# A change to a kernel

A Trainium2 kernel in Tile for eight cores. Each change is traced through the code before it is run; then its result is given, and at the end why.

## The kernel

This version passes the check below.

~~~python
import numpy as np
import ml_dtypes
from concourse import mybir, bass
from concourse.libnrt import PhysicalAddress, get_dma_mask_from_physical, logical_to_physical_core_id
BF = mybir.dt.bfloat16
F32 = mybir.dt.float32
AF = mybir.ActivationFunctionType
OP = mybir.AluOpType
ET = mybir.EngineType
I32 = mybir.dt.int32
MAGIC = float(0x5F3759DF)
EPS = 1e-5
def input_shard_spec():
    return {"L0_attn_x": (("core_a", "core_b"), "hbm", None)}
def _consts():
    s = np.arange(128)[:, None]
    t = np.arange(128)[None, :]
    tri = (-1.0 / 16.0) * ((s <= t).astype(np.float32) - (s <= 63))
    causal = (s <= t).astype(np.float32)
    hi = (np.arange(128) > 63) * (-1.0 / 16.0)
    lo = (np.arange(128) <= 63) * (-1.0 / 16.0)
    cols = np.zeros((128, 4, 10), np.float32)
    for j in range(4):
        for c in range(4):
            if j == c:
                cols[:, j, c] += hi
            if j == c + 1:
                cols[:, j, c] += lo
            if j < c:
                cols[:, j, 4 + c] += hi + lo
            if j == c:
                cols[:, j, 4 + c] += lo
    cols[:, :, 8] = cols[:, :, 2] + cols[:, :, 3]
    cols[:, :, 9] = cols[:, :, 1] + cols[:, :, 8]
    return np.concatenate([tri, causal, cols.reshape(128, 40)], axis=1).astype(ml_dtypes.bfloat16)
SEQ = """
v1 T1 z0 v1e xnT1 v0 sp0 z1 v0e* v3 sp1 k1 v3e* tabE v2 pb1 v2e* k0 Ei1 pb0 q0 Ei0 kp1 fgmm E0 q1 kp0 kT1 fg
E1 kT0 g00 kTe1* kTe0 qp0 tabS S0 S1 S2 qg0 L1 amm0 qp1 la1 g10 am00* L2 S3 am01 am00p la2 sg10 amm1 L3 sg00
la3 g11 L4 g01 am10 send sg11 qg1 oA0 am11 sg01 oB0 tabA oA1 oC0 oB1 osb0 sqb0 osa0 oC1 sqa1 osa1 sqa0 osb1
sqb1 pm0 sqa2 osa2 pm1 rr0 osb2 rr1 R0 sqb3 osb3 xid0 sqb2 xid1 og0 R1 sqa3 pm2 og1 rr2 wo0 wo1 st0 xid2 R2
osa3 rs0 pm3 fill1 norm0 rr3 og2 tr0 R3 x2T0* xid3 st1 P0 wo2 og3 PT0 rs1* tabG ph00 st2 ph01 wo3 norm1 rs2*
gelu00 tr1 fill1 x2T1 gelu01 norm2 P1 Q00 st3 PT1 tr2 ph11 x2T2* Q01 rs3* gelu11 P2 ph10 QT0 PT2 V20 norm3 Q11
y0 ph20 gelu10 ph21 tr3 gelu21 Q10 x2T3 gelu20 P3 QT1 Q21 PT3* V21 Q20 y1 ph30 QT2 ph31 gelu30 V22 y2* gelu31
Q30 Q31 fill1 QT3* V23 y3
"""
def _phys(lg, node):
    return logical_to_physical_core_id(lg, node, trn_type="TRN2")
def kernel(tc, ins, outs):
    nc = tc.nc
    x_d, out_d = ins["L0_attn_x"], outs[0]
    W = {k.replace("L0_attn_", "").replace("L0_ffn_", "f_"): v for k, v in ins.items()}
    cm_d = nc.inline_tensor(_consts(), name="cmain")
    V, S, P, T = nc.vector, nc.scalar, nc.gpsimd, nc.tensor
    with tc.tile_pool(name="c", bufs=1) as cp, tc.psum_pool(name="ps", bufs=8) as pp:
        def sb(shape, dt, name):
            return cp.tile(shape, dt, name=name)
        def ps(shape, dt, name):
            return pp.tile(shape, dt, name=name, tag="ps")
        hin = sb([128, 2, 128], BF, "hin")
        every = [sb([128, 8, 256], BF, f"every{q}") for q in range(4)]
        scr = sb([128, 512], BF, "scr")
        V.memset(scr[:], 0.0)
        V.memset(hin[:], 0.0)
        xt = [sb([128, 2, 256], BF, f"x{h}") for h in range(2)]
        xv = x_d[:, :, :].rearrange("b (h c p) f -> h p (b c) f", h=2, p=128)
        nc.sync.dma_start(out=xt[0][:], in_=xv[0])
        nc.scalar.dma_start(out=xt[1][:], in_=xv[1])
        identt = sb([128, 128], BF, "ident")
        P.memset(identt[:], 0.0)
        P.affine_select(out=identt[:], in_=identt[:], compare_op=OP.not_equal, fill=1.0, base=0, pattern=[[-1, 128]], channel_multiplier=1)
        ident = identt[:]
        cm = sb([128, 296], BF, "cm")
        tri, causal = cm[:, 0:128], cm[:, 128:256]
        cols = cm[:, 256:296].rearrange("p (j e) -> p j e", j=4)
        def kload(key, n, k, eng):
            t = sb([128, k, n], BF, "w_" + key)
            eng.dma_start(out=t[:], in_=W[key][:, :].rearrange("(a p) n -> p a n", p=128))
            return t
        w1 = kload("gk_w1", 16, 2, nc.gpsimd)
        w2 = sb([16, 256], BF, "w2")
        nc.gpsimd.dma_start(out=w2[:], in_=W["gk_w2"][:, :])
        b2g = sb([1, 256], BF, "b2g")
        nc.sync.dma_start(out=b2g[:], in_=W["gk_b2"][:].rearrange("(o n) -> o n", o=1))
        wv = kload("Wv", 512, 2, nc.sync)
        wk = kload("Wk", 256, 2, nc.sync)
        nc.sync.dma_start(out=cm[:], in_=cm_d[:, :])
        wq = kload("Wq", 256, 2, nc.sync)
        wg = kload("Wg", 512, 2, nc.sync)
        wo0 = kload("Wo", 256, 4, nc.sync)
        gw = sb([128, 1], BF, "gw")
        nc.sync.dma_start(out=gw[:], in_=W["g_norm_w"][:].rearrange("(p o) -> p o", o=1))
        u1 = sb([128, 2, 128], BF, "u1")
        V.memset(u1[:], 0.0)
        v1b = sb([128, 1024], BF, "v1b")
        V.memset(v1b[64:128, :], 0.0)
        u2 = sb([128, 8, 128], BF, "u2")
        V.memset(u2[:], 0.0)
        v2 = sb([128, 256], BF, "v2")
        V.memset(v2[64:128, :], 0.0)
        nc.sync.dma_start(out=u1[:, :, 0:64], in_=W["f_U1"][:, :].rearrange("(a p) n -> p a n", p=128))
        nc.sync.dma_start(out=v1b[0:64, :], in_=W["f_V1"][:, :])
        nc.sync.dma_start(out=v1b[64:65, :], in_=W["f_b1"][:].rearrange("(o n) -> o n", o=1))
        nc.sync.dma_start(out=u2[:, :, 0:64], in_=W["f_U2"][:, :].rearrange("(a p) n -> p a n", p=128))
        nc.sync.dma_start(out=v2[0:64, :], in_=W["f_V2"][:, :])
        nc.sync.dma_start(out=v2[64:65, :], in_=W["f_b2"][:].rearrange("(o n) -> o n", o=1))
        ones = sb([1, 128], BF, "ones")
        P.memset(ones[:], 1.0)
        mhalf = sb([128, 2], F32, "mhalf")
        P.memset(mhalf[:], -0.5)
        lneight = sb([128, 1], F32, "lneight")
        P.memset(lneight[:], float(np.log(0.125)))
        epst = sb([128, 1], F32, "epst")
        P.memset(epst[:], EPS)
        o128 = sb([128, 1], BF, "o128")
        P.memset(o128[:], 1.0 / 128.0)
        dum = sb([1, 2], F32, "dum")
        P.memset(dum[:], 1.0)
        dumo = sb([1, 2], F32, "dumo")
        asb = [[sb([128, 2, 2, 128], BF, f"asb{h}{r}") for r in range(2)] for h in range(2)]
        def lateP():
            for h in range(2):
                for r in range(2):
                    P.memset(asb[h][r][:], 0.0)
        wo = sb([128, 4, 256], BF, "wo")
        def table(f):
            S.activation(dumo[:], dum[:], f)
        def stats(src, nm):
            st = sb([128, 2, 6], F32, f"st{nm}")
            mv = sb([128, 2, 2], F32, f"mv{nm}")
            for c in range(2):
                V.bn_stats(st[:, c, :], src[:, c, :])
            for c in range(2):
                V.bn_aggr(mv[:, c, :], st[:, c, :])
            return mv
        def rstd(mv, nm, pool):
            rs = sb([128, 2], F32, f"rs{nm}")
            if pool:
                ve = sb([128, 2], F32, f"ve{nm}")
                P.tensor_scalar(ve[:], mv[:, :, 1], EPS, None, OP.add)
                P.tensor_tensor(rs[:], ve[:], mhalf[:], OP.pow)
            else:
                S.activation(rs[:], mv[:, :, 1], AF.Abs_reciprocal_sqrt, bias=epst[:, 0:1])
            return rs
        def norm(src, mv, rs, nm):
            xn = sb([128, 2, 256], BF, f"xn{nm}")
            for c in range(2):
                V.tensor_scalar(xn[:, c, :], src[:, c, :], mv[:, c, 0:1], rs[:, c:c + 1], OP.subtract, OP.mult)
            return xn
        def transp(xn, nm):
            pt = ps([128, 2, 256], BF, f"pt{nm}")
            for c in range(2):
                for k in range(2):
                    T.transpose(pt[:, k, c * 128:(c + 1) * 128], xn[:, c, k * 128:(k + 1) * 128], ident)
            return pt
        xnT = sb([128, 2, 512], BF, "xnT")
        n = [sb([128, 2, 256], BF, f"n{h}") for h in range(2)]
        with tc.collective(replica_groups=[list(range(8))], shared_outs=[hin[:]] + [e[:] for e in every], sems=5) as cc, tc.manual_schedule():
            table(AF.Abs_reciprocal_sqrt)
            warm = ps([128, 512], F32, "warm")
            def fill(k):
                for _ in range(k):
                    T.matmul(warm[:], scr[:, 0:128], scr[:], start=True, stop=True)
            fill(6)
            st = [sb([128, 2, 6], F32, f"sta{h}") for h in range(2)]
            mva = [sb([128, 2, 2], F32, f"mva{h}") for h in range(2)]
            xna = [sb([128, 2, 256], BF, f"xna{h}") for h in range(2)]
            rsa = {}
            def bst(h, c):
                V.bn_stats(st[h][:, c, :], xt[h][:, c, :])
            def agg(h):
                for c in range(2):
                    V.bn_aggr(mva[h][:, c, :], st[h][:, c, :])
            def nrm(h):
                for c in range(2):
                    V.tensor_scalar(xna[h][:, c, :], xt[h][:, c, :], mva[h][:, c, 0:1], rsa[h][:, c:c + 1], OP.subtract, OP.mult)
            pw1 = ps([16, 2, 128], BF, "pw1")
            for k in range(2):
                T.transpose(pw1[:, k, :], w1[:, k, :], ident)
            w1T = sb([16, 2, 128], BF, "w1T")
            S.copy(w1T[:], pw1[:])
            fill(1)
            pw12 = ps([128, 2, 256], F32, "pw12")
            for k in range(2):
                T.matmul(pw12[:, k, :], w1T[:, k, :], w2[:], start=True, stop=True)
            w12 = sb([128, 2, 256], BF, "w12")
            pzs = [ps([128, 2, 256], F32, f"pz{hf}") for hf in range(2)]
            bst(0, 0)
            bst(0, 1)
            agg(0)
            rsa[0] = rstd(mva[0], "a0", False)
            S.copy(w12[:], pw12[:])
            bst(1, 0)
            nrm(0)
            bst(1, 1)
            agg(1)
            rsa[1] = rstd(mva[1], "a1", False)
            table(AF.Softplus)
            ptA = transp(xna[0], "a0")
            V.tensor_copy(xnT[:, :, 0:256], ptA[:])
            nrm(1)
            for hf in range(2):
                T.matmul(pzs[hf][:], ones[:], b2g[:].unsqueeze(1).to_broadcast([1, 2, 256]), start=True, stop=False, skip_group_check=True)
            fill(1)
            lateP()
            P.tensor_scalar(wo[:], wo0[:], gw[:, 0:1], 1.0, OP.mult, OP.mult)
            def zmm(hf):
                for c in range(2):
                    cs = slice(hf * 256 + c * 128, hf * 256 + c * 128 + 128)
                    for k in range(2):
                        T.matmul(pzs[hf][:, c, :], xnT[:, k, cs], w12[:, k, :], start=False, stop=(k == 1), skip_group_check=True)
            def sp(hf):
                S.activation(n[hf][:], pzs[hf][:], AF.Softplus, scale=-1.0)
            vs = [sb([128, 512], BF, f"vtok{c}") for c in range(4)]
            pv, pk, pb, pq, pg, pkT = {}, {}, {}, {}, {}, {}
            fgp = []
            def vmm(c):
                pv[c] = ps([128, 512], F32, f"pv{c}")
                for k in range(2):
                    T.matmul(pv[c][:], xnT[:, k, c * 128:(c + 1) * 128], wv[:, k, :], start=(k == 0), stop=(k == 1))
            def vev(c, eng):
                (S.copy if eng == "ACT" else V.tensor_copy)(vs[c][:], pv[c][:])
            def proj(dst, w, hf, nm):
                dst[hf] = ps([128, 2, 256], F32, f"{nm}{hf}")
                for i in range(2):
                    for k in range(2):
                        T.matmul(dst[hf][:, i, :], w[:, k, i * 128:i * 128 + 128], xnT[:, k, hf * 256:hf * 256 + 256], start=(k == 0), stop=(k == 1))
            def pbmm(hf):
                pb[hf] = ps([128, 2, 256], F32, f"pb{hf}")
                for i in range(2):
                    for c in range(2):
                        T.matmul(pb[hf][:, i, c * 128:(c + 1) * 128], n[hf][:, c, i * 128:i * 128 + 128], tri, start=True, stop=True)
            def fgmm():
                fgp.append(ps([128, 2, 10], F32, "fgp"))
                for i in range(2):
                    for c in range(4):
                        T.matmul(fgp[0][:, i, :], n[c // 2][:, c % 2, i * 128:i * 128 + 128], cols[:, c, :], start=(c == 0), stop=(c == 3))
            Ei = [sb([128, 2, 256], F32, f"Ei{i}") for i in range(2)]
            E = [sb([128, 2, 256], F32, f"E{i}") for i in range(2)]
            kp = [sb([128, 2, 256], BF, f"kp{i}") for i in range(2)]
            qp = [sb([128, 2, 256], BF, f"qp{i}") for i in range(2)]
            qg = [sb([128, 2, 256], BF, f"qg{i}") for i in range(2)]
            kT = [sb([128, 2, 2, 128], BF, f"kT{i}") for i in range(2)]
            fg = sb([128, 2, 10], F32, "fg")
            sg = [[sb([128, 2, 256], BF, f"sg{h}{par}") for par in range(2)] for h in range(2)]
            def kTmm(hf):
                pkT[hf] = ps([128, 2, 2, 128], BF, f"pkT{hf}")
                for i in range(2):
                    for c in range(2):
                        T.transpose(pkT[hf][:, c, i, :], kp[hf][:, i, c * 128:(c + 1) * 128], ident)
            pS = {}
            def Smm(c):
                if c % 2 == 0:
                    pS[c // 2] = ps([128, 2, 2, 128], F32, f"pS{c // 2}")
                for i in range(2):
                    for par in range(2):
                        h = 2 * i + par
                        T.matmul(pS[c // 2][par * 64:par * 64 + 64, c % 2, i, :], kT[c // 2][:, c % 2, i, par * 64:par * 64 + 64],
                                 vs[c][:, h * 128:(h + 1) * 128], start=(c % 2 == 0 and i == 0), stop=False, skip_group_check=True)
            L = [None] + [sb([128, 2, 128], BF, f"L{c}") for c in range(1, 5)]
            def lacc(c):
                T.matmul(pS[c // 2][:, c % 2], ident, L[c][:], start=False, stop=True, skip_group_check=True)
            def lmul(c):
                V.tensor_tensor(L[c + 1][:], pS[c // 2][:, c % 2], fg[:, :, c:c + 1].to_broadcast([128, 2, 128]), OP.mult)
            def sendL():
                for arm in tc.SwitchCoreId([ET.Pool], n=128):
                    lg, node = arm.logical, arm.node_id_4
                    r = lg % 8
                    me = arm.pa.phys
                    if r % 2 == 0:
                        dst = _phys(lg + 1, node)
                        pa = PhysicalAddress.from_phys(dst)
                        cc.remote_dma(hin[:], L[4][:], remote_sem=cc.sems[4], pid=pa.pnc, routing_id=pa.rid,
                                      dma_engine_mask=get_dma_mask_from_physical(me, dst))
                    else:
                        m = get_dma_mask_from_physical(_phys(lg - 1, node), me)
                        cc.wait_entry_barrier(synchronizes=[hin[:]])
                        cc.wait_inc(cc.sems[4], bin(m).count("1"), acquire=[hin[:]])
            def qgstep(hf):
                v4 = lambda t: t[:].rearrange("p r (c t) -> p r c t", c=2)
                P.tensor_tensor(v4(qg[hf]), v4(qp[hf]), fg[:, :, 4 + 2 * hf:6 + 2 * hf].unsqueeze(3).to_broadcast([128, 2, 2, 128]), OP.mult)
            def gmm(hf, par):
                pg[hf, par] = ps([128, 2, 256], F32, f"pg{hf}{par}")
                for i in range(2):
                    h = 2 * i + par
                    for k in range(2):
                        T.matmul(pg[hf, par][:, i, :], wg[:, k, h * 128:(h + 1) * 128], xnT[:, k, hf * 256:hf * 256 + 256], start=(k == 0), stop=(k == 1))
            cmask = causal.bitcast(mybir.dt.uint16)
            pA = {}
            def aview(t):
                return t[:].rearrange("p c r t -> p (c r) t")
            def amm(hf):
                pa_ = [ps([128, 2, 2, 128], F32, f"pA{hf}{par}") for par in range(2)]
                for c in range(2):
                    cs = slice(c * 128, (c + 1) * 128)
                    for pr_ in range(2):
                        for par in range(2):
                            rr = slice(par * 64, par * 64 + 64)
                            T.matmul(pa_[par][:, c, pr_, :], kp[hf][rr, pr_, cs], qp[hf][rr, pr_, cs], start=True, stop=True)
                for par in range(2):
                    pA[hf, par] = pa_[par]
            def amask(hf, par):
                V.copy_predicated(aview(asb[hf][par]), cmask.unsqueeze(1).to_broadcast([128, 4, 128]), aview(pA[hf, par]))
            arw = {}
            def araw(hf, par):
                t = arw[hf, par] = sb([128, 2, 2, 128], BF, f"araw{hf}{par}")
                S.copy(t[:], pA[hf, par][:])
            def apool(hf, par):
                t = arw[hf, par]
                P.tensor_tensor(aview(asb[hf][par]), aview(t), causal.unsqueeze(1).to_broadcast([128, 4, 128]), OP.mult)
            O = {}
            def oA(hf):
                O[hf] = [ps([128, 2, 2, 128], F32, f"O{hf}{par}") for par in range(2)]
                for par in range(2):
                    for c in range(2):
                        for pr_ in range(2):
                            h = 2 * pr_ + par
                            T.matmul(O[hf][par][:, pr_, c, :], vs[2 * hf + c][:, h * 128:(h + 1) * 128], asb[hf][par][:, c, pr_, :],
                                     start=(c == 0 and pr_ == 0), stop=False, skip_group_check=True)
            def oB(hf):
                for c in range(2):
                    g = 2 * hf + c
                    if g:
                        for pr_ in range(2):
                            for par in range(2):
                                rr = slice(par * 64, par * 64 + 64)
                                T.matmul(O[hf][par][:, pr_, c, :], L[g][rr, pr_, :], qp[hf][rr, pr_, c * 128:(c + 1) * 128],
                                         start=False, stop=False, skip_group_check=True)
            def oC(hf):
                for pr_ in range(2):
                    for par in range(2):
                        rr = slice(par * 64, par * 64 + 64)
                        T.matmul(O[hf][par][:, pr_], hin[rr, pr_, :], qg[hf][rr, pr_, :],
                                 start=False, stop=True, skip_group_check=True)
            def send(q, y):
                ov = out_d[:, :, :].rearrange("b (h q p) f -> q p (b h) f", h=2, q=4, p=128)[q]
                for arm in tc.SwitchCoreId([ET.Pool, ET.SP], n=128):
                    lg, node = arm.logical, arm.node_id_4
                    r = lg % 8
                    me = arm.pa.phys
                    if r:
                        dst = _phys(lg - r, node)
                        pa = PhysicalAddress.from_phys(dst)
                        cc.remote_dma(every[q][:, r], y[:], remote_sem=cc.sems[q], pid=pa.pnc, routing_id=pa.rid,
                                      dma_engine_mask=get_dma_mask_from_physical(me, dst))
                    else:
                        tot = sum(bin(get_dma_mask_from_physical(_phys(lg + s, node), me)).count("1") for s in range(1, 8))
                        nc.sync.dma_start(out=ov[:, 0], in_=y[:])
                        cc.wait_entry_barrier(synchronizes=[every[q][:]])
                        cc.wait_inc(cc.sems[q], tot, acquire=[every[q][:]])
                        nc.sync.dma_start(out=ov[:, 1:8], in_=every[q][:, 1:8])
            sqt = [sb([128, 2, 2, 128], BF, f"sq{c}") for c in range(4)]
            ost = [sb([128, 2, 2, 128], BF, f"os{c}") for c in range(4)]
            rrt = [sb([128, 2, 2], BF, f"rr{c}") for c in range(4)]
            ogt = [sb([128, 2, 2, 128], BF, f"og{c}") for c in range(4)]
            st = [sb([128, 6], F32, f"stf{c}") for c in range(4)]
            mv = [sb([128, 2], F32, f"mvf{c}") for c in range(4)]
            ve = [sb([128, 1], F32, f"vef{c}") for c in range(4)]
            rs = [sb([128, 1], F32, f"rsf{c}") for c in range(4)]
            xn = [sb([128, 256], BF, f"xnf{c}") for c in range(4)]
            x2T = [sb([128, 2, 128], BF, f"x2T{c}") for c in range(4)]
            PT = [sb([128, 128], BF, f"PT{c}") for c in range(4)]
            hh = [sb([128, 8, 128], BF, f"hh{c}") for c in range(4)]
            QT = [sb([128, 128], BF, f"QT{c}") for c in range(4)]
            yt = [sb([128, 256], BF, f"y{c}") for c in range(4)]
            for c in range(4):
                for t in (PT[c], QT[c]):
                    P.memset(t[64:128, :], 0.0)
                    P.memset(t[64:65, :], 1.0)
            pm, R, pw, pt2, pP, ph, pQ = ({} for _ in range(7))
            f2 = lambda t: t.rearrange("p a r t -> p (a r t)")
            def sq(c, par):
                S.activation(sqt[c][:, par], O[c // 2][par][:, :, c % 2, :], AF.Square)
            def os(c, par):
                V.tensor_tensor(ost[c][:, par], O[c // 2][par][:, :, c % 2, :], sg[c // 2][par][:, :, (c % 2) * 128:(c % 2) * 128 + 128], OP.mult)
            def pmstep(c):
                pm[c] = ps([128, 2, 2], F32, f"pm{c}")
                for par in range(2):
                    for pr_ in range(2):
                        T.matmul(pm[c][:, par, pr_:pr_ + 1], sqt[c][:, par, pr_, :], o128[:], start=True, stop=True)
            def rrstep(c):
                S.activation(rrt[c][:], pm[c][:], AF.Abs_reciprocal_sqrt, bias=epst[:, 0:1])
            def Rstep(c):
                R[c] = ps([128, 2, 2, 128], F32, f"R{c}")
                for par in range(2):
                    for pr_ in range(2):
                        T.matmul(R[c][:, par, pr_, :], rrt[c][:, par, pr_:pr_ + 1].to_broadcast([128, 128]), ident, start=True, stop=True)
            def ogstep(c):
                V.tensor_tensor(f2(ogt[c][:]), f2(ost[c][:]), f2(R[c][:]), OP.mult)
            def xid(c):
                pw_ = ps([128, 512], F32, f"pw{c}")
                pw[c] = pw_[:, 0:256]
                pP[c] = pw_[:, 256:384]
                pQ[c] = pw_[:, 384:512]
                T.matmul(pw[c], ident, xt[c // 2][:, c % 2, :], start=True, stop=False, skip_group_check=True)
            def wostep(c):
                for h in range(4):
                    T.matmul(pw[c], ogt[c][:, h % 2, h // 2, :], wo[:, h, :], start=False, stop=(h == 3), skip_group_check=True)
            def stats2(c):
                V.bn_stats(st[c][:], pw[c])
                V.bn_aggr(mv[c][:], st[c][:])
            def rs2(c, ch):
                if not ch:
                    S.activation(rs[c][:], mv[c][:, 1:2], AF.Abs_reciprocal_sqrt, bias=epst[:, 0:1])
                else:
                    P.tensor_scalar(ve[c][:], mv[c][:, 1:2], EPS, None, OP.add)
                    P.tensor_tensor(rs[c][:], ve[c][:], mhalf[:, 0:1], OP.pow)
            def norm2(c):
                V.tensor_scalar(xn[c][:], pw[c], mv[c][:, 0:1], rs[c][:, 0:1], OP.subtract, OP.mult)
            def tr2(c):
                pt2[c] = ps([128, 2, 128], BF, f"pt2{c}")
                for k in range(2):
                    T.transpose(pt2[c][:, k, :], xn[c][:, k * 128:(k + 1) * 128], ident)
            def x2Tstep(c, ch):
                (S.copy if ch else V.tensor_copy)(x2T[c][:], pt2[c][:])
            def Pstep(c):
                for k in range(2):
                    T.matmul(pP[c], u1[:, k, :], x2T[c][:, k, :], start=False, stop=(k == 1), skip_group_check=True)
            def PTstep(c, ch):
                (V.tensor_copy if ch else S.copy)(PT[c][0:64, :], pP[c][0:64, :])
            def phstep(c, a):
                ph[c, a] = ps([128, 4, 128], F32, f"ph{c}{a}")
                for e in range(4):
                    j = 4 * a + e
                    T.matmul(ph[c, a][:, e, :], v1b[:, j * 128:(j + 1) * 128], PT[c][:], start=True, stop=True)
            def gelu(c, a):
                S.activation(hh[c][:, 4 * a:4 * a + 4, :], ph[c, a][:], AF.Gelu_apprx_tanh)
            def Qstep(c, a):
                for e in range(4):
                    j = 4 * a + e
                    T.matmul(pQ[c], u2[:, j, :], hh[c][:, j, :], start=False, stop=(j > 5), skip_group_check=True)
            def QTstep(c, ch):
                (S.copy if ch else V.tensor_copy)(QT[c][0:64, :], pQ[c][0:64, :])
            def V2step(c):
                T.matmul(pw[c], QT[c][:], v2[:], start=False, stop=True, skip_group_check=True)
            def ystep(c, ch):
                (V.tensor_copy if ch else S.copy)(yt[c][:], pw[c])
                send(c, yt[c])
            def T1step():
                pkT["a1"] = transp(xna[1], "a1")
            F = {"T1": lambda ch: T1step(), "xnT1": lambda ch: V.tensor_copy(xnT[:, :, 256:512], pkT["a1"][:]), "tabE": lambda ch: table(AF.Exp), "tabS": lambda ch: table(AF.Silu),
                 "tabA": lambda ch: table(AF.Abs_reciprocal_sqrt), "tabG": lambda ch: table(AF.Gelu_apprx_tanh),
                 "fgmm": lambda ch: fgmm(), "fg": lambda ch: S.activation(fg[:], fgp[0][:], AF.Exp),
                 "send": lambda ch: sendL()}
            for h in range(2):
                F[f"z{h}"] = lambda ch, h=h: zmm(h)
                F[f"sp{h}"] = lambda ch, h=h: sp(h)
                F[f"k{h}"] = lambda ch, h=h: proj(pk, wk, h, "pk")
                F[f"q{h}"] = lambda ch, h=h: proj(pq, wq, h, "pq")
                F[f"pb{h}"] = lambda ch, h=h: pbmm(h)
                F[f"Ei{h}"] = lambda ch, h=h: S.activation(Ei[h][:], pb[h][:], AF.Exp, scale=-1.0)
                F[f"E{h}"] = lambda ch, h=h: S.activation(E[h][:], pb[h][:], AF.Exp, bias=lneight[:, 0:1])
                F[f"kp{h}"] = lambda ch, h=h: V.tensor_tensor(kp[h][:], pk[h][:], Ei[h][:], OP.mult)
                F[f"qp{h}"] = lambda ch, h=h: V.tensor_tensor(qp[h][:], pq[h][:], E[h][:], OP.mult)
                F[f"kT{h}"] = lambda ch, h=h: kTmm(h)
                F[f"kTe{h}"] = lambda ch, h=h: (S.copy if ch else V.tensor_copy)(kT[h][:], pkT[h][:])
                F[f"amm{h}"] = lambda ch, h=h: amm(h)
                F[f"qg{h}"] = lambda ch, h=h: qgstep(h)
                F[f"oA{h}"] = lambda ch, h=h: oA(h)
                F[f"oB{h}"] = lambda ch, h=h: oB(h)
                F[f"oC{h}"] = lambda ch, h=h: oC(h)
                for par in range(2):
                    F[f"am{h}{par}"] = lambda ch, h=h, par=par: araw(h, par) if ch else amask(h, par)
                    F[f"am{h}{par}p"] = lambda ch, h=h, par=par: apool(h, par)
                    F[f"g{h}{par}"] = lambda ch, h=h, par=par: gmm(h, par)
                    F[f"sg{h}{par}"] = lambda ch, h=h, par=par: S.activation(sg[h][par][:], pg[h, par][:], AF.Silu)
            for c in range(4):
                F[f"v{c}"] = lambda ch, c=c: vmm(c)
                F[f"v{c}e"] = lambda ch, c=c: vev(c, "DVE" if ch else "ACT")
                F[f"S{c}"] = lambda ch, c=c: Smm(c)
                F[f"la{c}"] = lambda ch, c=c: lacc(c)
                F[f"L{c + 1}"] = lambda ch, c=c: lmul(c)
                F[f"sqa{c}"] = lambda ch, c=c: sq(c, 0)
                F[f"sqb{c}"] = lambda ch, c=c: sq(c, 1)
                F[f"osa{c}"] = lambda ch, c=c: os(c, 1)
                F[f"osb{c}"] = lambda ch, c=c: os(c, 0)
                F[f"pm{c}"] = lambda ch, c=c: pmstep(c)
                F[f"rr{c}"] = lambda ch, c=c: rrstep(c)
                F[f"R{c}"] = lambda ch, c=c: Rstep(c)
                F[f"xid{c}"] = lambda ch, c=c: xid(c)
                F[f"og{c}"] = lambda ch, c=c: ogstep(c)
                F[f"wo{c}"] = lambda ch, c=c: wostep(c)
                F[f"st{c}"] = lambda ch, c=c: stats2(c)
                F[f"rs{c}"] = lambda ch, c=c: rs2(c, ch)
                F[f"norm{c}"] = lambda ch, c=c: norm2(c)
                F[f"tr{c}"] = lambda ch, c=c: tr2(c)
                F[f"x2T{c}"] = lambda ch, c=c: x2Tstep(c, ch)
                F[f"P{c}"] = lambda ch, c=c: Pstep(c)
                F[f"PT{c}"] = lambda ch, c=c: PTstep(c, ch)
                for a in range(2):
                    F[f"ph{c}{a}"] = lambda ch, c=c, a=a: phstep(c, a)
                    F[f"gelu{c}{a}"] = lambda ch, c=c, a=a: gelu(c, a)
                    F[f"Q{c}{a}"] = lambda ch, c=c, a=a: Qstep(c, a)
                F[f"QT{c}"] = lambda ch, c=c: QTstep(c, ch)
                F[f"V2{c}"] = lambda ch, c=c: V2step(c)
                F[f"y{c}"] = lambda ch, c=c: ystep(c, ch)
            for w in SEQ.split():
                if w.startswith("fill"):
                    fill(int(w[4:]))
                else:
                    F[w.rstrip("*")](1 if w.endswith("*") else 0)
~~~

## The check

Each version is built for the chip and then run in the instruction-level simulator with its race detector on. The run must end, and the outputs must be finite and agree with the reference within bounds. A version can fail by a data race, a semaphore race, a deadlock, NaN or inf, wrong values, a read of memory that it has not written, or a refusal by the build. The simulator fills memory that was never written with NaN and refuses most reads of bytes that still belong to an earlier tile. Tile gives a tile its slot at its first write; tiles of one tag take their slots in the order in which the code first writes them, while other ready work may be reordered; a deadlock over slots is found when the kernel is built.

## Change 1, to the kernel above

~~~diff
--- before.py
+++ after.py
@@ -76,9 +76,9 @@
             t = sb([128, k, n], BF, "w_" + key)
             eng.dma_start(out=t[:], in_=W[key][:, :].rearrange("(a p) n -> p a n", p=128))
             return t
-        w1 = kload("gk_w1", 16, 2, nc.gpsimd)
+        w1 = kload("gk_w1", 16, 2, nc.sync)
         w2 = sb([16, 256], BF, "w2")
-        nc.gpsimd.dma_start(out=w2[:], in_=W["gk_w2"][:, :])
+        nc.sync.dma_start(out=w2[:], in_=W["gk_w2"][:, :])
         b2g = sb([1, 256], BF, "b2g")
         nc.sync.dma_start(out=b2g[:], in_=W["gk_b2"][:].rearrange("(o n) -> o n", o=1))
         wv = kload("Wv", 512, 2, nc.sync)
@@ -177,30 +177,33 @@
             for k in range(2):
                 T.transpose(pw1[:, k, :], w1[:, k, :], ident)
             w1T = sb([16, 2, 128], BF, "w1T")
-            S.copy(w1T[:], pw1[:])
+            nma = sb([128, 2], F32, "nma")
             fill(1)
-            pw12 = ps([128, 2, 256], F32, "pw12")
-            for k in range(2):
-                T.matmul(pw12[:, k, :], w1T[:, k, :], w2[:], start=True, stop=True)
             w12 = sb([128, 2, 256], BF, "w12")
             pzs = [ps([128, 2, 256], F32, f"pz{hf}") for hf in range(2)]
             bst(0, 0)
             bst(0, 1)
             agg(0)
             rsa[0] = rstd(mva[0], "a0", False)
-            S.copy(w12[:], pw12[:])
             bst(1, 0)
-            nrm(0)
+            V.scalar_tensor_tensor(nma[:], mva[0][:, :, 0], -1.0, rsa[0][:], OP.mult, OP.mult)
             bst(1, 1)
             agg(1)
+            S.copy(w1T[:], pw1[:])
+            pw12 = ps([128, 2, 256], F32, "pw12")
+            for k in range(2):
+                T.matmul(pw12[:, k, :], w1T[:, k, :], w2[:], start=True, stop=True)
+            S.activation(xna[0][:, 0, :], xt[0][:, 0, :], AF.Identity, bias=nma[:, 0:1], scale=rsa[0][:, 0:1])
+            S.activation(xna[0][:, 1, :], xt[0][:, 1, :], AF.Identity, bias=nma[:, 1:2], scale=rsa[0][:, 1:2])
             rsa[1] = rstd(mva[1], "a1", False)
+            S.copy(w12[:], pw12[:])
             table(AF.Softplus)
+            fill(1)
             ptA = transp(xna[0], "a0")
+            nrm(1)
             V.tensor_copy(xnT[:, :, 0:256], ptA[:])
-            nrm(1)
             for hf in range(2):
                 T.matmul(pzs[hf][:], ones[:], b2g[:].unsqueeze(1).to_broadcast([1, 2, 256]), start=True, stop=False, skip_group_check=True)
-            fill(1)
             lateP()
             P.tensor_scalar(wo[:], wo0[:], gw[:, 0:1], 1.0, OP.mult, OP.mult)
             def zmm(hf):
~~~

### Trace

1. Hunk by hunk.
   - `w1` and `w2` loads move from `nc.gpsimd` to `nc.sync`: SBUF `w_gk_w1` [128,2,16] and `w2` [16,256], both bf16.
   - New SBUF tile `nma` [128,2] F32.
   - `S.copy(w1T[:], pw1[:])`, the `pw12` tile and its two matmuls move after `agg(1)`; `pw1` and `pw12` are tag "ps", one bank each.
   - `nrm(0)` is removed. A `V.scalar_tensor_tensor` into `nma` and two `S.activation(... AF.Identity ...)` into `xna[0]` replace it.
   - `S.copy(w12...)` moves after `rsa[1]`.
   - `fill(1)` moves before `ptA`.
   - `nrm(1)` moves before the `xnT[:, :, 0:256]` copy.

2. DMA move. Is either load a cast or a transpose, which would bind it to one queue kind? The Trainium skill's DMA page says a cast needs the GpSimd path and a plain copy may use SP. The input dtypes are not printed. `b2g`, `wv` and `wk` of the same dict already go through `nc.sync` into bf16 tiles, so a lone float32 `gk_w1` or `gk_w2` is the only way to a refusal. The line that would settle it is absent. Descriptors for `w1`: 256 rows of 32 bytes, 16 engines, far below 65,535.

3. Readers of the loads: the `T.transpose(pw1...)` pair reads `w1`, and the `pw12` matmuls read `w2`. Both are tiles tracked for RAW, so the wait follows the new queue. SP has no earlier entry waiting on compute that depends on these: before them stands only `xt[0]`. Later SP entries for `u1`, `v1b`, `u2` and `v2` wait on V memsets, which are issued ahead of all statistics.

4. Queue orders under the manual schedule.
   - ACT: table, rstd a0, copy w1T, Identity c=0, Identity c=1, rstd a1, copy w12, table Softplus.
   - DVE: bst(0,0), bst(0,1), agg(0), bst(1,0), nma, bst(1,1), agg(1), nrm(1), copy of ptA.
   - PE: 6 fills, 2 transposes, 1 fill, 2 matmuls to pw12, 1 fill, 4 transposes to ptA, 2 bias matmuls.

   Can these lock? `nma` waits on rstd a0, which waits on agg(0): done earlier on DVE. The Identity pair waits on `nma`, which needs nothing later from ACT. rstd a1 waits on agg(1), behind `nma` only. pw12 waits on `w1T`, which is behind rstd a0. ptA waits on the Identity pair. nrm(1) waits on rstd a1, and the copy of ptA on PE. Every edge points backward, so no cycle forms.

5. PSUM slots of tag "ps", 8 banks, by first write: warm, pw1, pw12, ptA, pz0, pz1. `pzs` is created before `pw12`, but a slot is taken at first write, and the bias matmuls come after ptA. That is 6 tiles with no reuse. The old first-write order was the same: warm, pw1, pw12, ptA, pz0, pz1. Later tiles keep their rotation, and pw1 and pw12 are released by ACT copies that stand before Softplus. pv1 and its successors can therefore take banks without waiting on anything behind them.

6. Arithmetic of the new path. `nma = (mean * -1.0) * rstd`, with in0 `mva[0][:, :, 0]` as [128,2] at step 2 and in1 `rsa[0][:]` as [128,2]. The shapes agree. Both inputs are SBUF tiles starting at partition 0, so the differing-quadrant refusal does not arise. ACTIVATE gives func(scale*in + bias) = x*rstd - mean*rstd, equal to (x-mean)*rstd up to fp32 rounding before the bf16 write. Column c=0 uses `0:1` and c=1 uses `1:2`, in scale and bias alike. Bias and scale as [128,1] pointers are legal.

7. Table question: does Identity see a wrong set? The Trainium skill's ScalarE page lists identity and copy as filler in every set, and loads are placed by the compiler. No corruption follows.

8. Is all of `xna[0]` written before `transp`? The two activations write [:,0,:] and [:,1,:], the whole tile. `nrm(1)` writes all of `xna[1]`, read at `T1`. `xnT` columns 0:256 are written before `v1` reads 128:256; columns 256:512 still come from token `xnT1`, after `T1`.

9. `fill(1)` before ptA writes `warm` only; no engine reads that bank, so no bank pairing changes. `w12` is written after pw12's matmuls and read first by `z0` in SEQ, later on PE. The bias matmuls with `start=True` still precede `zmm`, on the same queue, so the bits of pz0 and pz1 are set as before. Collective semaphores and `sendL` are untouched. SBUF grows by 32 bytes per partition (8 bytes of data, padded).

10. Weighing: no fault found. The riskiest new access is ACT reading `nma` and `rsa[0]` as pointers; the `V.scalar_tensor_tensor(nma[:], ...)` line writes all of `nma` first, and the tracked RAW edge closes it. The remaining doubt is the unseen dtype of the two moved loads. The forecast is a pass.

Verdict before the run: it passes the check (chance of passing: 91 in 100).

### Result

The version passed the check.

## Why change 1 passed

A near version read memory that it had not written, or went out of bounds:

~~~text
concourse.bass_interp.WorkerFailure: Worker process crashed during simulation: 1 (exit code 1), 2 (exit code 1), 3 (exit code 1), 4 (exit code 1), 5 (exit code 1), 6 (exit code 1), 7 (exit code 1), 8 (exit code 1)
Worker 1 raised RuntimeError: Attempt to read data for sbuf tensor w1T_194 (id: 50) accessed memory that's uninitialized
(The other workers' errors are in this exception's `raised`, and on stderr.)
~~~

From that version to this one:

~~~diff
--- before.py
+++ after.py
@@ -180,7 +180,4 @@
             nma = sb([128, 2], F32, "nma")
             fill(1)
-            pw12 = ps([128, 2, 256], F32, "pw12")
-            for k in range(2):
-                T.matmul(pw12[:, k, :], w1T[:, k, :], w2[:], start=True, stop=True)
             w12 = sb([128, 2, 256], BF, "w12")
             pzs = [ps([128, 2, 256], F32, f"pz{hf}") for hf in range(2)]
@@ -194,4 +191,7 @@
             agg(1)
             S.copy(w1T[:], pw1[:])
+            pw12 = ps([128, 2, 256], F32, "pw12")
+            for k in range(2):
+                T.matmul(pw12[:, k, :], w1T[:, k, :], w2[:], start=True, stop=True)
             S.activation(xna[0][:, 0, :], xt[0][:, 0, :], AF.Identity, bias=nma[:, 0:1], scale=rsa[0][:, 0:1])
             S.activation(xna[0][:, 1, :], xt[0][:, 1, :], AF.Identity, bias=nma[:, 1:2], scale=rsa[0][:, 1:2])
~~~

The most fragile place is `w1T`. Its writer `S.copy(w1T[:], pw1[:])` now comes after `agg(1)`, so every reader has to be traced after it. Tile derives a RAW wait from the order in which the code records accesses: a read recorded before any write has no producer to wait for.

The near version has the copy in its new place but still traces `T.matmul(pw12[:, k, :], w1T[:, k, :], w2[:], ...)` right after `fill(1)`. Its message names `w1T_194` as uninitialized. The differing lines move `pw12` and its two matmuls below the copy, and that alone gives them a producer. The code and the message support this rule together.

The rest of the chain follows in order:
- `S.copy(w12[:], pw12[:])` is recorded after the matmuls, and `zmm` reads `w12` later, at `z0`.
- `V.scalar_tensor_tensor(nma[:], ...)` is recorded after `rstd(mva[0], ...)` and before both Identity activations. These fill both halves of `xna[0]` before `transp(xna[0], "a0")`.

The waits make no cycle. The PE matmuls wait on an ACT copy whose only ACT predecessors are the issue of the `xt[1]` load, the table load and the a0 rstd. That rstd needs `agg(0)` on DVE.

The Identity form x·rstd − mean·rstd equals the replaced subtract-and-multiply up to rounding.

The trace in hindsight. The forecast was right. Step 4 came nearest to deciding it: its ACT and PE lists are correct on recount (6 fills, 2 transposes, 1 fill, 2 matmuls, 1 fill, 4 transposes, 2 bias matmuls). It also states the edge between the `w1T` copy and the matmuls ("pw12 waits on `w1T`"), but it uses it only to rule out a cycle. It does not say that the edge exists because the matmuls are recorded after the copy, and step 9 makes that order check only for `w12`. Step 10 ranks `nma` and `rsa[0]` as the riskiest access, while the near run shows that the moved `w1T` write is the sensitive one. Step 2 left the dtypes of `gk_w1` and `gk_w2` open, since they are not printed; the pass shows that the build accepted both loads on `nc.sync`. Steps 6 and 8 hold on recount. The chip itself was not run.

To carry over. When a change moves the write of an on-chip tile later in a Tile kernel, list each read of that tile in code order and check that it stands after the new write. A read traced before any write of the tile gets no wait for a producer and can meet unwritten memory or bytes that still belong to an earlier tile.
